# A change to a kernel

A Trainium2 kernel in raw Bass. Each change is traced through the code before it is run; then its result is given, and at the end why.

## The inputs

From the reference program:

~~~python
kernel_name = 'mk_adaln_ffn_d1_seqx_r4_a2b83c'
_drawn_inputs = setup_inputs
def setup_inputs(seed: int=0):
    np.random.seed(seed)
    _w = jnp.asarray
    def _rec_inputs():
        import jax
        import jax.numpy as jnp
        _rk = jax.random.key(seed)
        x = -7.109e-05 + 0.9999 * jax.random.normal(jax.random.fold_in(_rk, 1), (32, 64, 512), jnp.float32)
        _lenS = 64 - jax.random.randint(jax.random.fold_in(_rk, 7), (32,), 0, max(1, 64 // 4) + 1, jnp.int32)
        _lenS2 = 64 - jax.random.randint(jax.random.fold_in(_rk, 8), (32,), 0, max(1, 64 // 4) + 1, jnp.int32)
        itok_B_1_198 = jax.random.randint(jax.random.fold_in(_rk, 11), (32,), 1, 199, jnp.int32)
        return (x, itok_B_1_198)
    x, itok_B_1_198 = _rec_inputs()
    def _L0_cond_setup():
        import jax, jax.numpy as jnp
        import numpy as np
        B, C, T = (128, 64, 512)
        S, D = (200, 64)
        key = jax.random.key(seed)
        k1, k2, k3 = jax.random.split(key, 3)
        x = jax.random.normal(k1, (B, C, T), dtype=jnp.float32)
        conditions = jax.random.randint(k2, (B,), 0, S, dtype=jnp.int64)
        weights = jax.random.normal(k3, (S, C, D), dtype=jnp.float32) / jnp.sqrt(jnp.float32(C))
        return {'x': x, 'conditions': conditions, 'weights': weights}
    _L0_cond_all = _L0_cond_setup()
    _L0_cond_in = {k: v for k, v in _L0_cond_all.items() if k in ('weights',)}
    del _L0_cond_all
    def _L0_ffn_setup():
        import jax, jax.numpy as jnp
        import numpy as np
        E = 8
        CAPACITY_FACTOR = 1.25
        B, T, H, I = (4, 256, 512, 352)
        key = jax.random.key(seed)
        k0, k1, k2, k3, k4 = jax.random.split(key, 5)
        x = jax.random.normal(k0, (B, T, H), jnp.float32)
        Wr = jax.random.normal(k1, (E, H), jnp.float32) * 0.02
        Wg = jax.random.normal(k2, (E, I, H), jnp.float32) * 0.02
        Wu = jax.random.normal(k3, (E, I, H), jnp.float32) * 0.02
        Wd = jax.random.normal(k4, (E, H, I), jnp.float32) * 0.02
        return {'x': x, 'Wr': Wr, 'Wg': Wg, 'Wu': Wu, 'Wd': Wd}
    _L0_ffn_all = _L0_ffn_setup()
    _L0_ffn_in = {k: v for k, v in _L0_ffn_all.items() if k in ('Wr', 'Wg', 'Wu', 'Wd')}
    del _L0_ffn_all
    return {'x': x, 'itok_B_1_198': itok_B_1_198, 'L0_cond_weights': _L0_cond_in['weights'], 'L0_ffn_Wr': _L0_ffn_in['Wr'], 'L0_ffn_Wg': _L0_ffn_in['Wg'], 'L0_ffn_Wu': _L0_ffn_in['Wu'], 'L0_ffn_Wd': _L0_ffn_in['Wd']}
def setup_inputs(seed=0):
    import zlib
    import numpy as np
    out = dict(_drawn_inputs(seed))
    spreads = {}
    factors = {'L0_cond_weights': 4.589,
     'L0_ffn_Wr': 5.386,
     'L0_ffn_Wg': 4.656,
     'L0_ffn_Wu': 4.544,
     'L0_ffn_Wd': 4.542}
    for name, (base, spread) in spreads.items():
        noise = np.random.default_rng([zlib.crc32(name.encode()), seed]).standard_normal(out[name].shape)
        drawn = base * np.exp(spread * noise) if base else spread * noise
        out[name] = jnp.asarray(drawn.astype(out[name].dtype))
    for name, factor in factors.items():
        out[name] = (out[name] * factor).astype(out[name].dtype)
    return out
~~~

## The kernel

This version passes the check below.

~~~python
from contextlib import ExitStack
import concourse.bass as bass
from concourse import mybir
B, C, D, H = 32, 64, 64, 512
N = B * D
S = 200
E, I = 8, 352
TOP = 2
CAP = int(1.25 * (N * TOP / E))
P = 128
TT = N // P
KH = H // P
KI = (I + P - 1) // P
IP = KI * P
IR = I - (KI - 1) * P
TPE = CAP // P
NT = E * TPE
A = TOP * TT
Q = 32
PLACED = B // 2
CQ = P // PLACED
CP = C // CQ
FAR = 100000
UNIT = [(k * 2 * I, (k + 1) * 2 * I) for k in range(KH)] + [(KH * 2 * I, KH * 2 * I + KI * H)]
NU = len(UNIT)
DOWN = UNIT[-1][0]
WC = UNIT[-1][1]
XR = 4
NM = TT // 2
HALF = TT // 2
AQ = 8
BEFORE_RANKS = 4
EARLY_OUT = 0
HELD = 3
W0_EARLY = 1
LG = ((0, 3), (3, 5), (5, 7), (7, NM))
GATED = 2 * LG[1][1]
EARLY_PAIRS = 2
WARM_UP = 10
KEEP_WARM = 18
PASS = 2 * TPE
FIRST = TPE + 1
PASSES = (NT - FIRST) // PASS
AHEAD = TPE
F32 = mybir.dt.float32
F32R = mybir.dt.float32r
BF16 = mybir.dt.bfloat16
F16 = mybir.dt.float16
I32 = mybir.dt.int32
U32 = mybir.dt.uint32
U16 = mybir.dt.uint16
ALU = mybir.AluOpType
ACT = mybir.ActivationFunctionType
AX = mybir.AxisListType.X
def build(nc, x, cond, wcond, wr, wgu, wd, out):
    xf_dram = nc.dram_tensor("xf_dram", (N, H), F32, kind="Internal").ap()
    gates_dram = nc.dram_tensor("gates_dram", (N, E), F32, kind="Internal").ap()
    ctx = ExitStack()
    with ctx:
        def sb(name, shape, dt=F32):
            return ctx.enter_context(nc.sbuf_tensor(name, shape, dt))
        def pb(name):
            return ctx.enter_context(nc.psum_tensor(name, [P, 512], F32))
        def pb2(name):
            return ctx.enter_context(nc.psum_tensor(name, [P, 2, 512], F32))
        def sem(name):
            return ctx.enter_context(nc.semaphore(name))
        ident = sb("ident", [P, P])
        upper = sb("upper", [P, P], BF16)
        upper_odd = sb("upper_odd", [P, P], BF16)
        ones = sb("ones", [P, P], BF16)
        iota_e = sb("iota_e", [P, E])
        iota_q = sb("iota_q", [P, P, AQ], F16)
        iota_t = sb("iota_t", [P, NT, A], F16)
        number = sb("number", [P, NT, A], F16)
        spare = sb("spare", [P, NT])
        carry = sb("carry", [P, E, A + 1])
        condb = sb("condb", [P, HALF + 1], I32)
        row_i = sb("row_i", [P, 1], I32)
        part_i = sb("part_i", [P, 2], I32)
        part = sb("part", [P, 2])
        cidx = sb("cidx", [P, HALF + 1], U32)
        wq = sb("wq", [P, TT, D])
        wr_sb = sb("wr_sb", [P, KH, Q])
        x_sb = sb("x_sb", [P, TT, H])
        turned_sb = sb("turned_sb", [P, XR, KH, P])
        xrT = sb("xrT", [P, 2, 2 * P])
        xr = sb("xr", [P, TT, E])
        lg = sb("lg", [P, TT, E])
        ex = sb("ex", [P, TT, E])
        sm = sb("sm", [P, TT])
        v8 = sb("v8", [P, TT, 8])
        i8 = sb("i8", [P, TT, 8], U32)
        ohp = sb("ohp", [P, E, A + 1], BF16)
        oh = ohp[:, :, 1:A + 1]
        run = sb("run", [P, E, A + 1])
        more = sb("more", [1, E], U16)
        rk = sb("rk", [P, E, A])
        warm = rk[:, :, :].rearrange("p e a -> p (e a)").bitcast(BF16)
        r1 = sb("r1", [P, A])
        over = sb("over", [P, A])
        slot_f = sb("slot_f", [P, A])
        slot = sb("slot", [P, A], I32)
        slot_i = sb("slot_i", [P, 2, A], I32)
        slot_tp = sb("slot_tp", [P, 2, A], F16)
        pick_t = sb("pick_t", [P, NT, A], F16)
        odd = sb("odd", [P, NT], U32)
        token = sb("token", [P, NT], U32)
        empty = sb("empty", [P, NT])
        src_row = sb("src_row", [P, NT], U32)
        dst_row = sb("dst_row", [P, NT], U32)
        raw = sb("raw", [P, WC])
        whi = sb("whi", [P, 2, WC], F32R)
        wlo = sb("wlo", [P, 2, WC], F32R)
        xhi = sb("xhi", [P, 3, H], F32R)
        xlo = sb("xlo", [P, 3, H], F32R)
        g_sb = sb("g_sb", [P, I])
        h_sb = sb("h_sb", [P, IP])
        hhi = sb("hhi", [P, 3, IP], F32R)
        hlo = sb("hlo", [P, 3, IP], F32R)
        tiles = sb("tiles", [P, TT * H])
        gate = sb("gate", [P, TT, E])
        gate_g = sb("gate_g", [P, TPE, E])
        xf_sb = tiles[:, :].rearrange("p (j h) -> p j h", h=H)
        xg = tiles[:, 0:TPE * H].rearrange("p (t h) -> p t h", h=H)
        y_sb = tiles[:, TPE * H:TPE * 2 * H].rearrange("p (t h) -> p t h", h=H)
        wsel_sb = tiles[:, TT * H - CP * D:TT * H]
        pick_p = (turned_sb[:, :, :, :].rearrange("p r k c -> p (r k c)").bitcast(F16)
                  .rearrange("p (g q a) -> p g q a", q=P, a=AQ))
        low_banks = [pb(f"bank{n}") for n in range(4)]
        ps_lg = pb2("bank4_5")
        ps_last = pb2("bank6_7")
        bank = low_banks + [ps_lg[:, 0, :], ps_lg[:, 1, :], ps_last[:, 0, :], ps_last[:, 1, :]]
        ps_tT = ps_xf = bank[0:XR]
        ps_xrT, ps_xr = bank[6:8]
        ps_total = bank[6][:, 0:E * (A + 1)]
        ps_slot = bank[6][:, 512 - NT:512]
        ps_rank = bank[7][:, 0:E * A]
        ps_hT, ps_xT, ps_y = bank[7], bank[2], bank[0:2]
        consts = sem("consts")
        CONSTS = 17
        IDENT = 3
        RANKS = 12
        pad_ok = sem("pad_ok")
        warm_clear = sem("warm_clear")
        cond_in = sem("cond_in")
        wr_in = sem("wr_in")
        x_in = [sem(f"x_in{m}") for m in range(NM)]
        part_ok = sem("part_ok")
        cidx_ok = sem("cidx_ok")
        wsel_in = sem("wsel_in")
        row_in = [sem(f"row_in{g}") for g in range(len(LG) - 1)]
        placed = [sem(f"placed{g}") for g in range(1, len(LG))]
        tT_ps = sem("tT_ps")
        tT_act_ok = sem("tT_act_ok")
        tT_dve_ok = sem("tT_dve_ok")
        xrT_ps = sem("xrT_ps")
        xrT_ok = sem("xrT_ok")
        xr_ps = sem("xr_ps")
        xr_ok = sem("xr_ok")
        lg_ps = sem("lg_ps")
        top_ok = sem("top_ok")
        sub_ok = sem("sub_ok")
        gates_ok = sem("gates_ok")
        ex_ok = sem("ex_ok")
        route = sem("route")
        xf_ps = sem("xf_ps")
        xf_ok = sem("xf_ok")
        xf_out = sem("xf_out")
        gates_out = sem("gates_out")
        oh_ok = sem("oh_ok")
        rank_ps = sem("rank_ps")
        more_ok = sem("more_ok")
        slot_ok = sem("slot_ok")
        what_ok = sem("what_ok")
        pick_ok = sem("pick_ok")
        oh_clear = sem("oh_clear")
        slot_ps = sem("slot_ps")
        lists_ok = sem("lists_ok")
        out_init = sem("out_init")
        raw_in = [sem(f"raw_in{u}") for u in range(NU)]
        whi_ok = sem("whi_ok")
        wlo0_ok = sem("wlo0_ok")
        wlo_ok = sem("wlo_ok")
        gate_in = [sem(f"gate_in{t}") for t in range(TPE)]
        xg_in = [sem(f"xg_in{t}") for t in range(TPE)]
        xT_ps = sem("xT_ps")
        xhi_ok = sem("xhi_ok")
        xlo_ok = sem("xlo_ok")
        gu_ps = sem("gu_ps")
        silu_warm = sem("silu_warm")
        silu_ok = sem("silu_ok")
        h_ok = sem("h_ok")
        hT_ps = sem("hT_ps")
        hhi_ok = sem("hhi_ok")
        hlo_ok = sem("hlo_ok")
        y_ps = sem("y_ps")
        y_ok = sem("y_ok")
        y_out = [sem(f"y_out{t}") for t in range(TPE)]
        block = ctx.enter_context(nc.Block())
        x_t = x.rearrange("(j p) h -> p j h", p=P)
        xf_t = xf_dram.rearrange("(j p) h -> p j h", p=P)
        out_t = out[0:N, :].rearrange("(j p) h -> p j h", p=P)
        TURN_DVE = [1, 2, 5, 6, 9]
        TURN_ACT = [j for j in range(TT) if j not in TURN_DVE]
        def group_of(j):
            return [g for g, (a, b) in enumerate(LG) if a * 2 <= j < b * 2][0]
        def lg_view(a, b):
            banks, first = (ps_lg, 0) if b <= LG[2][1] * 2 else (ps_last, LG[3][0] * 2)
            return (banks[:, :, (a - first) // 2 * E:(b - first) // 2 * E]
                    .rearrange("p o (j e) -> p j o e", e=E))
        def lg_of(j):
            return lg_view(j // 2 * 2, j // 2 * 2 + 2)[:, 0, j % 2, :]
        def tile(i, s):
            return i * PASS + s
        def known(i, s):
            return tile(i, s) if isinstance(i, int) else FIRST
        def expert(i, s):
            return i * (PASS // TPE) + s // TPE
        def half_of(s):
            return (s // TPE) % 2
        def gate_up_banks(i, s):
            return bank[3:5] if known(i, s) == 1 else bank[5:7]
        def x_buffer(s):
            return 2 if s % TPE == TPE - 1 else s % TPE % 2
        def passed_over(eng, i, s, full, short):
            more_there = eng.value_load(more[0:1, bass.ds(expert(i, s), 1)])
            with eng.If(more_there > 0):
                full()
            with eng.Else():
                short()
        def over_slots(eng, step):
            def steps(i, s):
                if s % TPE < TPE - 2:
                    step(i, s, 1)
                elif s % TPE == TPE - 2:
                    def both():
                        step(i, s, 1)
                        step(i, s + 1, 1)
                    passed_over(eng, i, s, both, lambda: step(i, s, 2))
            for s in range(FIRST):
                steps(0, s)
            with eng.Fori(0, PASSES) as i:
                for s in range(FIRST, FIRST + PASS):
                    steps(i, s)
            for s in range(FIRST, NT - PASS * PASSES):
                steps(PASSES, s)
        def tile_before(eng, i, s, do):
            if s % TPE == 0:
                passed_over(eng, i, s - 1, lambda: do(i, s - 1, 1), lambda: do(i, s - 2, 2))
            else:
                do(i, s - 1, 1)
        @block.sync
        def _(sp):
            def load_x(m):
                js = slice(m * 2, m * 2 + 2)
                sp.dma_start(x_sb[:, js, :], x_t[:, js, :]).then_inc(x_in[m], 16)
            sp.dma_start(condb[:, :], cond[:, :]).then_inc(cond_in, 16)
            load_x(0)
            load_x(1)
            sp.dma_start(wr_sb[:, :, :], wr[:, :, :]).then_inc(wr_in, 16)
            for m in range(2, NM):
                load_x(m)
            def place(j):
                sp.dma_start(wq[:, j, :], wsel_sb[(j - HALF) * 2 * CQ:(j - HALF + 1) * 2 * CQ, :]
                             .rearrange("q (c d) -> q c d", d=D)).then_inc(placed[group_of(j) - 1], 16)
            sp.wait_ge(wsel_in, 16)
            for j in range(HALF, TT):
                place(j)
            def load_unit(e, u):
                a, b = UNIT[u]
                if u < KH:
                    sp.dma_start(raw[:, a:b], wgu[bass.ds(e, 1), u * P:(u + 1) * P, :]
                                 .rearrange("o p i -> (o p) i")).then_inc(raw_in[u], 16)
                else:
                    full = (KI - 1) * P
                    sp.dma_start(raw[:, a:a + (KI - 1) * H].rearrange("p (c h) -> p c h", c=KI - 1),
                                 wd[bass.ds(e, 1), 0:full, :]
                                 .rearrange("o (c p) h -> p (o c) h", p=P)).then_inc(raw_in[u], 16)
                    sp.dma_start(raw[0:IR, a + (KI - 1) * H:b], wd[bass.ds(e, 1), full:I, :]
                                 .rearrange("o p h -> (o p) h")).then_inc(raw_in[u], 16)
            sp.wait_ge(pad_ok, 1)
            for u in range(KH):
                load_unit(0, u)
            def init_out(q):
                for m in range(q * XR // 2, (q + 1) * XR // 2):
                    sp.wait_ge(x_in[m], 16)
                sp.dma_start(out_t[:, q * XR:(q + 1) * XR, :],
                             x_sb[:, q * XR:(q + 1) * XR, :]).then_inc(out_init, 16)
            for q in range(EARLY_OUT):
                init_out(q)
            for m in range(NM - 1):
                sp.wait_ge(xf_ok, m * 2 + 2)
                sp.dma_start(xf_t[:, m * 2:m * 2 + 2, :],
                             xf_sb[:, m * 2:m * 2 + 2, :]).then_inc(xf_out, 16)
            for j in range(TT - 2, TT):
                sp.wait_ge(xf_ok, j + 1)
                sp.dma_start(xf_t[:, j:j + 1, :], xf_sb[:, j:j + 1, :]).then_inc(xf_out, 16)
            sp.wait_ge(gates_ok, 2)
            sp.dma_start(gates_dram.rearrange("(j p) e -> p j e", p=P),
                         gate[:, :, :]).then_inc(gates_out, 16)
            load_unit(0, KH)
            sp.wait_ge(xg_in[0], 16)
            for u in range(NU):
                sp.wait_ge(wlo0_ok, u + 1)
                load_unit(1, u)
            for t in range(AHEAD):
                sp.wait_ge(xg_in[t], 16)
            for q in range(EARLY_OUT, TT // XR):
                init_out(q)
            sp.dma_start(out[N:N + CAP, :].rearrange("(t p) h -> p t h", p=P),
                         x_sb[:, 0:TPE, :]).then_inc(out_init, 16)
            with sp.Fori(2, E) as e:
                for u in range(NU):
                    sp.wait_ge(wlo_ok, (e - 2) * NU + u + 1)
                    load_unit(e, u)
            for t in range(TPE):
                sp.wait_ge(y_out[t], 16 * E)
        @block.gpsimd
        def _(pool):
            nc.gpsimd.iota(row_i[:, :], [[0, 1]], base=0,
                           channel_multiplier=1).then_inc(consts, 1)
            nc.gpsimd.memset(ident[:, :], 0.0).then_inc(consts, 1)
            pool.wait_ge(consts, 2)
            nc.gpsimd.affine_select(out=ident[:, :], in_=ident[:, :], compare_op=ALU.not_equal,
                                    fill=1.0, base=0, pattern=[[-1, P]],
                                    channel_multiplier=1).then_inc(consts, 1)
            pool.wait_ge(cidx_ok, 2)
            nc.gpsimd.indirect_dma_start(
                out=wsel_sb[:, :], out_offset=None,
                in_=wcond.rearrange("(r c) d -> r (c d)", c=CP),
                in_offset=bass.IndirectOffsetOnAxis(ap=cidx[:, HALF:HALF + 1], axis=0),
            ).then_inc(wsel_in, 16)
            for j in range(HALF):
                nc.gpsimd.indirect_dma_start(
                    out=wq[:, j, :], out_offset=None, in_=wcond[:, :],
                    in_offset=bass.IndirectOffsetOnAxis(ap=cidx[:, j:j + 1], axis=0),
                ).then_inc(row_in[group_of(j)], 16)
            nc.gpsimd.memset(ones[:, :], 1.0).then_inc(consts, 1)
            nc.gpsimd.memset(upper[:, :], 1.0).then_inc(consts, 1)
            pool.wait_ge(consts, IDENT + 2)
            nc.gpsimd.affine_select(out=upper[:, :], in_=upper[:, :], compare_op=ALU.is_ge,
                                    fill=0.0, base=0, pattern=[[1, P]],
                                    channel_multiplier=-1).then_inc(consts, 1)
            nc.gpsimd.iota(iota_e[:, :], [[1, E]], base=0, channel_multiplier=0,
                           allow_small_or_imprecise_dtypes=True).then_inc(consts, 1)
            nc.gpsimd.memset(carry[:, :, :], 1.0).then_inc(consts, 1)
            pool.wait_ge(consts, IDENT + 5)
            nc.gpsimd.tensor_copy(upper_odd[:, :], upper[:, :]).then_inc(consts, 1)
            nc.gpsimd.memset(carry[:, :, 0:1], 0.0).then_inc(consts, 1)
            pool.wait_ge(consts, IDENT + 7)
            nc.gpsimd.memset(upper_odd[0:C, C:P], 0.0).then_inc(consts, 1)
            pool.wait_ge(consts, RANKS - 1)
            nc.gpsimd.memset(upper_odd[C:P, 0:C], 1.0).then_inc(consts, 1)
            pool.wait_ge(consts, RANKS)
            for t, pattern, base, step in (
                    (iota_t[:, :, :], [[1, NT], [0, A]], 0, 0),
                    (number[:, :, :], [[0, NT], [0, TOP], [P, TT]], 1, 1),
                    (iota_q[:, :, :], [[1, P], [0, AQ]], 0, 0),
                    (spare[:, :], [[0, E], [P, TPE]], N, 1)):
                nc.gpsimd.iota(t, pattern, base=base, channel_multiplier=step,
                               allow_small_or_imprecise_dtypes=True).then_inc(consts, 1)
            nc.gpsimd.memset(h_sb[:, I:IP], 0.0).then_inc(consts, 1)
            pool.wait_ge(lists_ok, 1)
            pool.wait_ge(xf_out, 16 * (TT // 2 + 1))
            def gather(n):
                if n >= TPE:
                    pool.wait_ge(xT_ps, n - TPE + 1)
                nc.gpsimd.indirect_dma_start(
                    out=xg[:, n % TPE, :], out_offset=None, in_=xf_dram[:, :],
                    in_offset=bass.IndirectOffsetOnAxis(ap=src_row[:, n:n + 1], axis=0),
                ).then_inc(xg_in[n % TPE], 16)
            def gather_gates(n):
                if n >= TPE:
                    pool.wait_ge(y_ok, n - TPE + 1)
                nc.gpsimd.indirect_dma_start(
                    out=gate_g[:, n % TPE, :], out_offset=None, in_=gates_dram[:, :],
                    in_offset=bass.IndirectOffsetOnAxis(ap=src_row[:, n:n + 1], axis=0),
                ).then_inc(gate_in[n % TPE], 16)
            def scatter(n):
                if n % TPE == 0 and n > 0:
                    for q in range(TPE):
                        pool.wait_ge(y_out[q], 16 * (n // TPE))
                pool.wait_ge(y_ok, n + 1)
                nc.gpsimd.indirect_dma_start(
                    out=out[:, :], in_=y_sb[:, n % TPE, :], in_offset=None,
                    out_offset=bass.IndirectOffsetOnAxis(ap=dst_row[:, n:n + 1], axis=0),
                    compute_op=ALU.add,
                ).then_inc(y_out[n % TPE], 16)
            for n in range(AHEAD):
                gather(n)
            pool.wait_ge(gates_out, 16)
            for n in range(AHEAD):
                gather_gates(n)
            pool.wait_ge(lists_ok, 2)
            for n in range(NT):
                if n + AHEAD < NT:
                    gather(n + AHEAD)
                    gather_gates(n + AHEAD)
                if n == HELD:
                    pool.wait_ge(out_init, 16 * (TT // XR + 1))
                if n >= HELD:
                    for scattered in range(0 if n == HELD else n, n + 1):
                        scatter(scattered)
        @block.scalar
        def _(act):
            def xf_copy(n, s):
                act.wait_ge(xf_ps, n + 1)
                nc.scalar.activation(xf_sb[:, bass.ds(n, 1), 0:H], ps_xf[s][:, :].unsqueeze(1),
                                     ACT.Copy).then_inc(xf_ok, 1)
            for j in TURN_ACT:
                act.wait_ge(tT_ps, j + 1)
                if j >= XR:
                    act.wait_ge(xrT_ps, j // 2 - 1)
                nc.scalar.activation(turned_sb[:, j % XR, :, :],
                                     ps_tT[j % XR][:, :].rearrange("p (k c) -> p k c", k=KH),
                                     ACT.Copy).then_inc(tT_act_ok, 1)
            def w_high(u, half, e):
                a, b = UNIT[u]
                act.wait_ge(raw_in[u], (e + 1) * (16 if u < KH else 32))
                nc.scalar.activation(whi[:, half, a:b], raw[:, a:b], ACT.Copy).then_inc(whi_ok, 1)
            def exps(h):
                act.wait_ge(sub_ok, (1, 3)[h])
                js = (slice(0, GATED), slice(GATED, TT))[h]
                nc.scalar.activation(ex[:, js, :], lg[:, js, :], ACT.Exp).then_inc(ex_ok, 1)
            for n in range(2):
                xf_copy(n, n)
            exps(0)
            for n in range(2, XR):
                xf_copy(n, n)
            for u in range(W0_EARLY):
                w_high(u, 0, 0)
            for n in range(XR, XR + 2):
                xf_copy(n, n - XR)
            exps(1)
            for n in range(XR + 2, 2 * XR):
                xf_copy(n, n - XR)
            with act.Fori(2, TT // XR) as i:
                for s in range(XR):
                    xf_copy(i * XR + s, s)
            for u in range(W0_EARLY, KH):
                w_high(u, 0, 0)
            def x_high(i, s, n):
                act.wait_ge(xT_ps, tile(i, s) + 1)
                nc.scalar.activation(xhi[:, x_buffer(s), :], ps_xT[:, :],
                                     ACT.Copy).then_inc(xhi_ok, n)
            def next_w_high(i, s):
                if 1 <= known(i, s) <= NT - TPE:
                    w_high((s - 1) % NU, ((s - 1) // NU + 1) % 2, expert(i, s - 1) + 1)
            def y_scale(i, s, n):
                act.wait_ge(y_ps, tile(i, s) + 1)
                if known(i, s) >= TPE:
                    act.wait_ge(y_out[s % TPE], expert(i, s) * 16)
                act.wait_ge(gate_in[s % TPE], (expert(i, s) + 1) * 16)
                gates = gate_g[:, s % TPE, bass.ds(expert(i, s), 1)]
                nc.scalar.activation(y_sb[:, s % TPE, :], ps_y[s % 2][:, :], ACT.Copy,
                                     scale=gates).then_inc(y_ok, n)
            def step(i, s, n):
                if known(i, s) + n < NT:
                    x_high(i, s + n, n)
                act.wait_ge(gu_ps, tile(i, s) + 1)
                nc.scalar.activation(g_sb[:, :], gate_up_banks(i, s)[0][:, 0:I],
                                     ACT.Silu).then_inc(silu_ok, n)
                for t in range(s, s + n):
                    next_w_high(i, t)
                act.wait_ge(hT_ps, tile(i, s) + 1)
                nc.scalar.activation(hhi[:, x_buffer(s), :], ps_hT[:, 0:IP],
                                     ACT.Copy).then_inc(hhi_ok, n)
                if known(i, s) > 0:
                    tile_before(act, i, s, y_scale)
            act.wait_ge(consts, IDENT)
            nc.scalar.activation(g_sb[:, 0:1], ident[:, 0:1], ACT.Silu).then_inc(silu_warm, 1)
            x_high(0, 0, 1)
            w_high(KH, 0, 0)
            act.wait_ge(silu_warm, 1)
            act.wait_ge(more_ok, 1)
            over_slots(act, step)
            tile_before(act, PASSES, NT - PASS * PASSES, y_scale)
        @block.vector
        def _(dve):
            nc.vector.memset(warm[:, :], 0.0).then_inc(warm_clear, 1)
            dve.wait_ge(consts, 1)
            nc.vector.tensor_scalar(part_i[:, 0:1], row_i[:, :], CQ - 1, None,
                                    ALU.bitwise_and).then_inc(part_ok, 1)
            nc.vector.tensor_scalar(part_i[:, 1:2], row_i[:, :], C - 1, None,
                                    ALU.bitwise_and).then_inc(part_ok, 1)
            dve.wait_ge(part_ok, 2)
            nc.vector.tensor_copy(part[:, :], part_i[:, :]).then_inc(part_ok, 1)
            dve.wait_ge(part_ok, 3)
            dve.wait_ge(cond_in, 16)
            nc.vector.tensor_scalar(cidx[:, HALF:], condb[:, HALF:], float(CQ), part[:, 0:1],
                                    ALU.mult, ALU.add).then_inc(cidx_ok, 1)
            nc.vector.tensor_scalar(cidx[:, 0:HALF], condb[:, 0:HALF], float(C), part[:, 1:2],
                                    ALU.mult, ALU.add).then_inc(cidx_ok, 1)
            nc.vector.memset(ohp[:, :, 0:1], 0.0).then_inc(oh_clear, 1)
            nc.vector.memset(raw[IR:P, DOWN + (KI - 1) * H:WC], 0.0).then_inc(pad_ok, 1)
            chain = [0]
            def link(ins):
                chain[0] += 1
                ins.then_inc(route, 1)
                dve.wait_ge(route, chain[0])
            def turn_copy(j):
                dve.wait_ge(tT_ps, j + 1)
                if j >= XR:
                    dve.wait_ge(xrT_ps, j // 2 - 1)
                nc.vector.tensor_copy(
                    turned_sb[:, j % XR, :, :],
                    ps_tT[j % XR][:, :].rearrange("p (k c) -> p k c", k=KH)).then_inc(tT_dve_ok, 1)
            def xrT_copy(m):
                dve.wait_ge(xrT_ps, m + 1)
                nc.vector.tensor_copy(xrT[:, m % 2, :], ps_xrT[:, 0:2 * P]).then_inc(xrT_ok, 1)
            def xr_sum(m):
                dve.wait_ge(xr_ps, m + 1)
                parts = ps_xr[:, 0:2 * P].rearrange("p (j k c) -> p j c k", j=2, k=KH)
                nc.vector.reduce_sum(xr[:, m * 2:m * 2 + 2, :], parts[:, :, 0:E, :],
                                     AX).then_inc(xr_ok, 1)
            def top_two(g):
                dve.wait_ge(lg_ps, g + 1)
                tiles_of = range(LG[g][0] * 2, LG[g][1] * 2)
                for j in tiles_of:
                    last = nc.vector.max(v8[:, j, :], lg_of(j))
                link(last)
                for j in tiles_of:
                    last = nc.vector.max_index(i8[:, j, :], v8[:, j, :], lg_of(j))
                last.then_inc(top_ok, 1)
                dve.wait_ge(top_ok, g + 1)
            top = i8[:, :, 0:TOP].rearrange("p j c -> p c j")
            def one_hot(h):
                js = slice(h * HALF, (h + 1) * HALF)
                wide = [P, E, TOP, HALF]
                nc.vector.tensor_tensor(
                    oh.rearrange("p e (c j) -> p e c j", c=TOP)[:, :, :, js],
                    iota_e[:, :].unsqueeze(2).unsqueeze(3).broadcast_to(wide),
                    top[:, :, js].unsqueeze(1).broadcast_to(wide),
                    ALU.is_equal).then_inc(oh_ok, 1)
            for m in range(NM):
                for j in TURN_DVE:
                    if j // 2 == m:
                        turn_copy(j)
                if m >= 1:
                    xrT_copy(m - 1)
                if m >= 2:
                    xr_sum(m - 2)
                if m in (6, 7):
                    top_two(m - 6)
            def subtract(a, b):
                nc.vector.tensor_tensor(lg[:, a:b, :].rearrange("p (j o) e -> p j o e", o=2),
                                        lg_view(a, b),
                                        v8[:, a:b, 0:1].rearrange("p (j o) e -> p j o e", o=2)
                                        .broadcast_to([P, (b - a) // 2, 2, E]),
                                        ALU.subtract).then_inc(sub_ok, 1)
            def gates(h):
                a, b = ((0, GATED), (GATED, TT))[h]
                dve.wait_ge(ex_ok, h + 1)
                link(nc.vector.reduce_sum(sm[:, a:b], ex[:, a:b, :], AX))
                link(nc.vector.reciprocal(sm[:, a:b], sm[:, a:b]))
                nc.vector.tensor_tensor(gate[:, a:b, :], ex[:, a:b, :],
                                        sm[:, a:b].unsqueeze(2).broadcast_to([P, b - a, E]),
                                        ALU.mult).then_inc(gates_ok, 1)
            subtract(0, GATED)
            xrT_copy(NM - 1)
            xr_sum(NM - 2)
            gates(0)
            xr_sum(NM - 1)
            dve.wait_ge(consts, RANKS)
            one_hot(0)
            top_two(2)
            top_two(3)
            subtract(GATED, LG[3][0] * 2)
            subtract(LG[3][0] * 2, TT)
            one_hot(1)
            gates(1)
            dve.wait_ge(oh_ok, 2)
            dve.wait_ge(rank_ps, 1)
            dve.wait_ge(consts, CONSTS)
            within = ps_rank.rearrange("p (e a) -> p e a", e=E)
            def flat(t):
                return t[:, :, :].rearrange("p e a -> p (e a)")
            link(nc.vector.tensor_tensor_scan(flat(run), flat(carry),
                                              ps_total, 0.0,
                                              ALU.mult, ALU.add))
            link(nc.vector.tensor_tensor(rk[:, :, :], run[:, :, 0:A], within, ALU.add))
            link(nc.vector.tensor_tensor(rk[:, :, :], rk[:, :, :], oh, ALU.mult))
            link(nc.vector.reduce_sum(r1[:, :], rk[:, :, :].rearrange("p e a -> p a e"), AX))
            nc.vector.tensor_scalar(over[:, :], r1[:, :], float(CAP), float(FAR),
                                    ALU.is_gt, ALU.mult)
            link(nc.vector.scalar_tensor_tensor(
                slot_f[:, :].rearrange("p (c j) -> p c j", c=TOP), top, float(CAP),
                r1[:, :].rearrange("p (c j) -> p c j", c=TOP), ALU.mult, ALU.add))
            link(nc.vector.scalar_tensor_tensor(slot[:, :], over[:, :], -1.0, slot_f[:, :],
                                                ALU.add, ALU.add))
            nc.vector.tensor_scalar(slot_i[:, 0, :], slot[:, :], P.bit_length() - 1, None,
                                    ALU.arith_shift_right)
            link(nc.vector.tensor_scalar(slot_i[:, 1, :], slot[:, :], P - 1, None, ALU.bitwise_and))
            nc.vector.tensor_copy(slot_tp[:, :, :], slot_i[:, :, :]).then_inc(slot_ok, 1)
            dve.wait_ge(slot_ok, 1)
            wide = [P, NT, A]
            link(nc.vector.tensor_tensor(pick_t[:, :, :], iota_t[:, :, :],
                                         slot_tp[:, 0, :].unsqueeze(1).broadcast_to(wide),
                                         ALU.is_equal))
            nc.vector.tensor_tensor(pick_t[:, :, :], pick_t[:, :, :], number[:, :, :],
                                    ALU.mult).then_inc(what_ok, 1)
            for q in range(A // AQ):
                nc.vector.tensor_tensor(
                    pick_p[:, q, :, :], iota_q[:, :, :],
                    slot_tp[:, 1, q * AQ:(q + 1) * AQ].unsqueeze(1).broadcast_to([P, P, AQ]),
                    ALU.is_equal).then_inc(pick_ok, 1)
            nc.vector.tensor_scalar(more[:, :].unsqueeze(2), run[0:1, :, A:A + 1],
                                    -float((TPE - 1) * P), 0.0,
                                    ALU.add, ALU.max).then_inc(more_ok, 1)
            def w0_low(u):
                a, b = UNIT[u]
                dve.wait_ge(whi_ok, u + 1)
                nc.vector.tensor_tensor(wlo[:, 0, a:b], raw[:, a:b], whi[:, 0, a:b].bitcast(F32),
                                        ALU.subtract).then_inc(wlo0_ok, 1)
            for u in range(W0_EARLY):
                w0_low(u)
            dve.wait_ge(slot_ps, 1)
            got = ps_slot
            nc.vector.tensor_scalar(src_row[:, :], got, -1.0, 0.0, ALU.add,
                                    ALU.max).then_inc(lists_ok, 1)
            nc.vector.scalar_tensor_tensor(empty[:, :], got, 0.0, spare[:, :], ALU.is_equal,
                                           ALU.mult)
            dve.wait_ge(lists_ok, 1)
            link(nc.vector.tensor_scalar(odd[:, :], src_row[:, :], 1, C, ALU.logical_shift_right,
                                         ALU.bitwise_and))
            link(nc.vector.tensor_tensor(token[:, :], src_row[:, :], odd[:, :], ALU.bitwise_xor))
            nc.vector.tensor_tensor(dst_row[:, :], token[:, :], empty[:, :],
                                    ALU.add).then_inc(lists_ok, 1)
            for u in range(W0_EARLY, KH):
                w0_low(u)
            def x_low(i, s, n):
                b = x_buffer(s)
                dve.wait_ge(xhi_ok, tile(i, s) + 1)
                nc.vector.tensor_tensor(xlo[:, b, :], ps_xT[:, :], xhi[:, b, :].bitcast(F32),
                                        ALU.subtract).then_inc(xlo_ok, n)
            def next_w_low(i, s):
                if 1 <= known(i, s) <= NT - TPE:
                    a, b = UNIT[(s - 1) % NU]
                    half = ((s - 1) // NU + 1) % 2
                    dve.wait_ge(whi_ok, tile(i, s) + NU)
                    nc.vector.tensor_tensor(wlo[:, half, a:b], raw[:, a:b],
                                            whi[:, half, a:b].bitcast(F32),
                                            ALU.subtract).then_inc(wlo_ok, 1)
            def step(i, s, n):
                if known(i, s) + n < NT:
                    x_low(i, s + n, n)
                dve.wait_ge(silu_ok, tile(i, s) + 1)
                nc.vector.tensor_tensor(h_sb[:, 0:I], g_sb[:, :], gate_up_banks(i, s)[1][:, 0:I],
                                        ALU.mult).then_inc(h_ok, n)
                for t in range(s, s + n):
                    next_w_low(i, t)
                dve.wait_ge(hhi_ok, tile(i, s) + 1)
                b = x_buffer(s)
                nc.vector.tensor_tensor(hlo[:, b, :], ps_hT[:, 0:IP], hhi[:, b, :].bitcast(F32),
                                        ALU.subtract).then_inc(hlo_ok, n)
            x_low(0, 0, 1)
            w0_low(KH)
            over_slots(dve, step)
        @block.tensor
        def _(pe):
            def turned(j):
                if j in TURN_ACT:
                    pe.wait_ge(tT_act_ok, TURN_ACT.index(j) + 1)
                else:
                    pe.wait_ge(tT_dve_ok, TURN_DVE.index(j) + 1)
            def x_tile_turn(j):
                pe.wait_ge(x_in[j // 2], 16)
                if j >= XR:
                    turned(j - XR)
                for k in range(KH):
                    last = nc.tensor.transpose(ps_tT[j % XR][:, k * P:(k + 1) * P],
                                               x_sb[:, j, k * P:(k + 1) * P], ident[:, :])
                last.then_inc(tT_ps, 1)
            def router(m):
                for j in (m * 2, m * 2 + 1):
                    turned(j)
                if m >= 1:
                    pe.wait_ge(xrT_ok, m)
                r = m * 2 % XR
                for k in range(KH):
                    last = nc.tensor.matmul(ps_xrT[k * Q:(k + 1) * Q, 0:2 * P]
                                            .rearrange("q (j c) -> q j c", j=2), wr_sb[:, k, :],
                                            turned_sb[:, r:r + 2, k, :], start=True, stop=True)
                last.then_inc(xrT_ps, 1)
            def turn(m):
                pe.wait_ge(xrT_ok, m + 1)
                if m >= 1:
                    pe.wait_ge(xr_ok, m)
                for j in range(2):
                    last = nc.tensor.transpose(ps_xr[:, j * P:(j + 1) * P],
                                               xrT[:, m % 2, j * P:(j + 1) * P], ident[:, :])
                last.then_inc(xr_ps, 1)
            def quadrants(j):
                low, high = slice(0, C), slice(C, P)
                return ((low, low), (high, high)) if j % 2 == 0 else ((low, high), (high, low))
            def logits(g):
                by_rows = [j for j in range(HALF) if group_of(j) == g]
                by_place = [j for j in range(HALF, TT) if group_of(j) == g]
                if by_rows:
                    pe.wait_ge(row_in[g], 16 * len(by_rows))
                if by_place:
                    pe.wait_ge(placed[g - 1], 16 * len(by_place))
                if 0 < g < 3:
                    pe.wait_ge(top_ok, g)
                for j in range(LG[g][0] * 2, LG[g][1] * 2):
                    pe.wait_ge(xr_ok, j // 2 + 1)
                    for rows, cols in quadrants(j):
                        last = nc.tensor.matmul(lg_of(j)[cols, :], wq[rows, j, :], xr[rows, j, :],
                                                start=True, stop=True)
                last.then_inc(lg_ps, 1)
            def condition(j):
                if j >= XR:
                    pe.wait_ge(xf_ok, j - XR + 2)
                for q in (0, 1):
                    for n in (j, j + 1):
                        rows, cols = quadrants(n)[q]
                        last = nc.tensor.matmul(ps_xf[n % XR][cols, :], wq[rows, n, :],
                                                x_sb[rows, n, :], start=True, stop=True)
                last.then_inc(xf_ps, 2)
            pe.wait_ge(warm_clear, 1)
            for _ in range(WARM_UP):
                nc.tensor.matmul(bank[4], warm[:, 0:P], warm[:, :], start=True, stop=True)
            pe.wait_ge(consts, IDENT)
            for m in range(NM):
                x_tile_turn(m * 2)
                x_tile_turn(m * 2 + 1)
                if m == 1:
                    pe.wait_ge(wr_in, 16)
                if m >= 1:
                    router(m - 1)
                if m >= 2:
                    turn(m - 2)
                if m in (6, 7):
                    logits(m - 6)
            condition(0)
            router(NM - 1)
            turn(NM - 2)
            condition(2)
            turn(NM - 1)
            logits(2)
            logits(3)
            after = EARLY_PAIRS * 2 + BEFORE_RANKS
            for j in range(EARLY_PAIRS * 2, after, 2):
                condition(j)
            pe.wait_ge(consts, RANKS)
            pe.wait_ge(oh_ok, 2)
            pe.wait_ge(oh_clear, 1)
            o = ohp[:, :, :].rearrange("p e a -> p (e a)")
            nc.tensor.matmul(ps_total, ones[:, :], o, start=True, stop=True)
            within = ps_rank.rearrange("p (e a) -> p e a", e=E)
            for o_j, left in enumerate((upper, upper_odd)):
                last = nc.tensor.matmul(within[:, :, o_j::2], left[:, :], oh[:, :, o_j::2],
                                        start=True, stop=True)
            last.then_inc(rank_ps, 1)
            for j in range(after, TT, 2):
                condition(j)
            pe.wait_ge(consts, CONSTS)
            pe.wait_ge(what_ok, 1)
            for a in range(A):
                if a % AQ == 0:
                    pe.wait_ge(pick_ok, a // AQ + 1)
                last = nc.tensor.matmul(ps_slot, pick_p[:, a // AQ, :, a % AQ], pick_t[:, :, a],
                                        start=(a == 0), stop=(a == A - 1))
            last.then_inc(slot_ps, 1)
            for _ in range(KEEP_WARM):
                nc.tensor.matmul(ps_hT[:, :], iota_q[:, 0:P // AQ, :]
                                 .rearrange("p q a -> p (q a)"),
                                 iota_q[:, 0:H // AQ, :].rearrange("p q a -> p (q a)"),
                                 start=True, stop=True)
            pe.wait_ge(xf_ok, TT)
            def x_turn(i, s, n):
                pe.wait_ge(xg_in[s % TPE], (expert(i, s) + 1) * 16)
                if known(i, s) > 0:
                    pe.wait_ge(xlo_ok, tile(i, s) - n + 1)
                for k in range(KH):
                    last = nc.tensor.transpose(ps_xT[:, k * P:(k + 1) * P],
                                               xg[:, s % TPE, k * P:(k + 1) * P], ident[:, :])
                last.then_inc(xT_ps, n)
            def gate_up(i, s, n, ks):
                half, b = half_of(s), x_buffer(s)
                ps_gate, ps_up = gate_up_banks(i, s)
                for left, rights in ((xhi, (whi, wlo)), (xlo, (whi,))):
                    if 0 in ks:
                        pe.wait_ge(xhi_ok if left is xhi else xlo_ok, tile(i, s) + 1)
                    for k in ks:
                        g, u = UNIT[k][0], UNIT[k][0] + I
                        c = slice(k * P, (k + 1) * P)
                        for right in rights:
                            for ps, o in ((ps_gate, g), (ps_up, u)):
                                last = nc.tensor.matmul(
                                    ps[:, 0:I], left[:, b, c], right[:, half, o:o + I],
                                    start=(k == 0 and left is xhi and right is whi),
                                    stop=(k == KH - 1 and left is xlo))
                if KH - 1 in ks:
                    last.then_inc(gu_ps, n)
            def down(i, s, n, cs):
                half, b = half_of(s), x_buffer(s)
                if 0 in cs:
                    pe.wait_ge(hlo_ok, tile(i, s) + 1)
                    if known(i, s) == 0:
                        pe.wait_ge(wlo0_ok, NU)
                    elif s % TPE == 0:
                        pe.wait_ge(wlo_ok, tile(i, s))
                    if known(i, s) > 1:
                        pe.wait_ge(y_ok, tile(i, s) - 1)
                for c in cs:
                    o = DOWN + c * H
                    for q, (left, right) in enumerate(((hhi, whi), (hhi, wlo), (hlo, whi))):
                        last = nc.tensor.matmul(ps_y[s % 2][:, :], left[:, b, c * P:(c + 1) * P],
                                                right[:, half, o:o + H],
                                                start=(c == 0 and q == 0),
                                                stop=(c == KI - 1 and q == 2))
                if KI - 1 in cs:
                    last.then_inc(y_ps, n)
            def turn_h(i, s, n):
                pe.wait_ge(h_ok, tile(i, s) + 1)
                for c in range(KI):
                    last = nc.tensor.transpose(ps_hT[:, c * P:(c + 1) * P],
                                               h_sb[:, c * P:(c + 1) * P], ident[:, :])
                last.then_inc(hT_ps, n)
            def step(i, s, n):
                if known(i, s) == 0:
                    pe.wait_ge(wlo0_ok, KH)
                elif s % TPE == 0:
                    pe.wait_ge(wlo_ok, tile(i, s) - NU + 2)
                if known(i, s) != 1:
                    gate_up(i, s, n, (0, 1))
                if known(i, s) + n < NT:
                    x_turn(i, s + n, n)
                if s % TPE == 0 and known(i, s) > 0:
                    pe.wait_ge(wlo_ok, tile(i, s) - 1)
                gate_up(i, s, n, (2, 3))
                if known(i, s) == 0:
                    gate_up(i, s + 1, n, (0, 1))
                    turn_h(i, s, n)
                else:
                    def around(i_down, s_down, n_down):
                        down(i_down, s_down, n_down, range(KI - 1))
                        turn_h(i, s, n)
                        down(i_down, s_down, n_down, (KI - 1,))
                    tile_before(pe, i, s, around)
            def whole_down(i, s, n):
                down(i, s, n, range(KI))
            pe.wait_ge(more_ok, 1)
            x_turn(0, 0, 1)
            over_slots(pe, step)
            tile_before(pe, PASSES, NT - PASS * PASSES, whole_down)
def kernel(x, itok_B_1_198, L0_cond_weights, L0_ffn_Wr, L0_ffn_Wg, L0_ffn_Wu, L0_ffn_Wd):
    import numpy as np
    import concourse.bacc as bacc
    from concourse.bass_utils import run_bass_kernel_spmd
    arrays = {
        "x": np.asarray(x).reshape(B * C, H),
        "cond": np.concatenate([
            np.repeat(np.asarray(itok_B_1_198).reshape(TT, 2)[0:HALF].T, C, axis=0),
            np.repeat(np.asarray(itok_B_1_198).reshape(B, 1)[B - PLACED:], CQ, axis=0)], axis=1),
        "wcond": np.asarray(L0_cond_weights).reshape(S * C, D),
        "wr": np.pad(np.asarray(L0_ffn_Wr).T.reshape(KH, P, E).transpose(1, 0, 2),
                     ((0, 0), (0, 0), (0, Q - E))),
        "wgu": np.concatenate([np.asarray(w).transpose(0, 2, 1) for w in (L0_ffn_Wg, L0_ffn_Wu)],
                              axis=2),
        "wd": np.asarray(L0_ffn_Wd).transpose(0, 2, 1),
    }
    arrays = {name: np.ascontiguousarray(a) for name, a in arrays.items()}
    nc = bacc.Bacc("TRN2", target_bir_lowering=False, num_devices=1)
    ins = [nc.dram_tensor(name, a.shape, mybir.dt.from_np(a.dtype), kind="ExternalInput").ap()
           for name, a in arrays.items()]
    out = nc.dram_tensor("out", (N + CAP, H), F32, kind="ExternalOutput").ap()
    build(nc, *ins, out)
    r = run_bass_kernel_spmd(nc, [arrays], core_ids=[0])
    return r.results[0]["out"][0:N].reshape(B, C, H)
~~~

## The check

Each version is built for the chip and then run in the instruction-level simulator with its race detector on. The run must end, and the outputs must be finite and agree with the reference within bounds. A version can fail by a data race, a semaphore race, a deadlock, NaN or inf, wrong values, a read of memory that it has not written, or a refusal by the build. The simulator fills memory that was never written with NaN and refuses most reads of bytes that still belong to an earlier tile.

## Change 1, to the kernel above

~~~diff
--- before.py
+++ after.py
@@ -34,10 +34,9 @@
 HELD = 3
 W0_EARLY = 1
 LG = ((0, 3), (3, 5), (5, 7), (7, NM))
-GATED = 2 * LG[1][1]
 EARLY_PAIRS = 2
 WARM_UP = 10
-KEEP_WARM = 18
+KEEP_WARM = 13
 PASS = 2 * TPE
 FIRST = TPE + 1
 PASSES = (NT - FIRST) // PASS
@@ -280,7 +279,7 @@
                     sp.dma_start(raw[0:IR, a + (KI - 1) * H:b], wd[bass.ds(e, 1), full:I, :]
                                  .rearrange("o p h -> (o p) h")).then_inc(raw_in[u], 16)
             sp.wait_ge(pad_ok, 1)
-            for u in range(KH):
+            for u in range(NU):
                 load_unit(0, u)
             def init_out(q):
                 for m in range(q * XR // 2, (q + 1) * XR // 2):
@@ -296,11 +295,10 @@
             for j in range(TT - 2, TT):
                 sp.wait_ge(xf_ok, j + 1)
                 sp.dma_start(xf_t[:, j:j + 1, :], xf_sb[:, j:j + 1, :]).then_inc(xf_out, 16)
-            sp.wait_ge(gates_ok, 2)
+            sp.wait_ge(xg_in[0], 16)
+            sp.wait_ge(gates_ok, 1)
             sp.dma_start(gates_dram.rearrange("(j p) e -> p j e", p=P),
                          gate[:, :, :]).then_inc(gates_out, 16)
-            load_unit(0, KH)
-            sp.wait_ge(xg_in[0], 16)
             for u in range(NU):
                 sp.wait_ge(wlo0_ok, u + 1)
                 load_unit(1, u)
@@ -419,25 +417,15 @@
                 a, b = UNIT[u]
                 act.wait_ge(raw_in[u], (e + 1) * (16 if u < KH else 32))
                 nc.scalar.activation(whi[:, half, a:b], raw[:, a:b], ACT.Copy).then_inc(whi_ok, 1)
-            def exps(h):
-                act.wait_ge(sub_ok, (1, 3)[h])
-                js = (slice(0, GATED), slice(GATED, TT))[h]
-                nc.scalar.activation(ex[:, js, :], lg[:, js, :], ACT.Exp).then_inc(ex_ok, 1)
-            for n in range(2):
+            for n in range(XR):
                 xf_copy(n, n)
-            exps(0)
-            for n in range(2, XR):
-                xf_copy(n, n)
+            with act.Fori(1, TT // XR) as i:
+                for s in range(XR):
+                    xf_copy(i * XR + s, s)
             for u in range(W0_EARLY):
                 w_high(u, 0, 0)
-            for n in range(XR, XR + 2):
-                xf_copy(n, n - XR)
-            exps(1)
-            for n in range(XR + 2, 2 * XR):
-                xf_copy(n, n - XR)
-            with act.Fori(2, TT // XR) as i:
-                for s in range(XR):
-                    xf_copy(i * XR + s, s)
+            act.wait_ge(sub_ok, 2)
+            nc.scalar.activation(ex[:, :, :], lg[:, :, :], ACT.Exp).then_inc(ex_ok, 1)
             for u in range(W0_EARLY, KH):
                 w_high(u, 0, 0)
             def x_high(i, s, n):
@@ -549,27 +537,23 @@
                                         v8[:, a:b, 0:1].rearrange("p (j o) e -> p j o e", o=2)
                                         .broadcast_to([P, (b - a) // 2, 2, E]),
                                         ALU.subtract).then_inc(sub_ok, 1)
-            def gates(h):
-                a, b = ((0, GATED), (GATED, TT))[h]
-                dve.wait_ge(ex_ok, h + 1)
-                link(nc.vector.reduce_sum(sm[:, a:b], ex[:, a:b, :], AX))
-                link(nc.vector.reciprocal(sm[:, a:b], sm[:, a:b]))
-                nc.vector.tensor_tensor(gate[:, a:b, :], ex[:, a:b, :],
-                                        sm[:, a:b].unsqueeze(2).broadcast_to([P, b - a, E]),
+            def gates():
+                dve.wait_ge(ex_ok, 1)
+                link(nc.vector.reduce_sum(sm[:, :], ex[:, :, :], AX))
+                link(nc.vector.reciprocal(sm[:, :], sm[:, :]))
+                nc.vector.tensor_tensor(gate[:, :, :], ex[:, :, :],
+                                        sm[:, :].unsqueeze(2).broadcast_to([P, TT, E]),
                                         ALU.mult).then_inc(gates_ok, 1)
-            subtract(0, GATED)
+            dve.wait_ge(consts, RANKS)
+            one_hot(0)
             xrT_copy(NM - 1)
             xr_sum(NM - 2)
-            gates(0)
             xr_sum(NM - 1)
-            dve.wait_ge(consts, RANKS)
-            one_hot(0)
             top_two(2)
             top_two(3)
-            subtract(GATED, LG[3][0] * 2)
             subtract(LG[3][0] * 2, TT)
             one_hot(1)
-            gates(1)
+            subtract(0, LG[3][0] * 2)
             dve.wait_ge(oh_ok, 2)
             dve.wait_ge(rank_ps, 1)
             dve.wait_ge(consts, CONSTS)
@@ -629,6 +613,7 @@
                                     ALU.add).then_inc(lists_ok, 1)
             for u in range(W0_EARLY, KH):
                 w0_low(u)
+            gates()
             def x_low(i, s, n):
                 b = x_buffer(s)
                 dve.wait_ge(xhi_ok, tile(i, s) + 1)
@@ -733,10 +718,10 @@
                     turn(m - 2)
                 if m in (6, 7):
                     logits(m - 6)
-            condition(0)
+            for j in range(0, EARLY_PAIRS * 2, 2):
+                condition(j)
             router(NM - 1)
             turn(NM - 2)
-            condition(2)
             turn(NM - 1)
             logits(2)
             logits(3)
~~~

### Trace

1. Hunks in order.
 - Constants: `GATED` is removed; `KEEP_WARM` goes from 18 to 13 (matmuls into `ps_hT`, bank 7).
 - SP: unit 4 (`KH`) of expert 0 loads with units 0 to 3 into `raw`, `raw_in[4]`.
 - SP: `xg_in[0]` is now awaited before the gates store, and `gates_ok` is awaited at 1.
 - ACT: all 16 `xf_copy` run first, then `w_high(0)`, then one `Exp` over `ex` behind `sub_ok` 2.
 - DVE: `gates()` becomes one block on `sm`, `ex`, `gate`; `one_hot(0)` moves earlier; there are two `subtract` calls instead of three, the second after `one_hot(1)`.
 - DVE: `gates()` runs after the `w0_low` loop.
 - PE: `condition(0)` and `condition(2)` both run before `router(NM - 1)`; they write `ps_xf`, banks 0 to 3.

2. Constants. `GATED` was used in `exps`, `gates` and `subtract`, and all of those uses are gone or replaced. Fewer warm-up matmuls only shorten a dead write to bank 7. Closed.

3. Early load of unit 4. Is the pad of `raw` ordered before it? `sp.wait_ge(pad_ok, 1)` stands before the loop, and the DMA writes rows 0 to `IR` of the last block while the memset writes rows `IR` to 127. The region has no other earlier user. `w_high(KH, 0, 0)` still waits `raw_in[4]` at 32, which the two DMAs supply. The next load of this unit waits `wlo0_ok` 5. Closed.

4. SP waits: can they form a cycle? `xg_in[0]` at 16 comes from `gather(0)`, which needs `lists_ok` 1 and `xf_out` 16*9. SP issues 7 + 2 = 9 stores before that wait. Pool issues the five row gathers before it waits `gates_out`. `gates_ok` 1 needs DVE `gates()`, which needs `ex_ok`, hence `sub_ok` 2. DVE's preceding `w0_low(1..3)` need `whi_ok` up to 4: ACT supplies `w_high(0)`, the Exp, then `w_high(1..3)`, none of them needing SP past this point. No cycle.

5. ACT order. The Fori runs i = 1, 2, 3, so `xf_copy` covers n = 4 to 15 in order; with 0 to 3 that is 16. PE's `condition(8..14)` follow `rank_ps`, which needs `oh_ok` 2, and DVE reaches `one_hot(1)` without needing ACT's Exp. `w_high(0)` then comes after `xf_copy(15)`; DVE's `w0_low(0)` stands after the `more` write, and PE's slot matmuls need only `what_ok` and `pick_ok`, both earlier on DVE. The chain ends.

6. DVE order. `one_hot(0)` reads `i8` for j 0 to 7; `LG` groups 0 and 1 cover j 0 to 9, done by `top_two(0)` and `top_two(1)`, each with a `top_ok` wait. PE `turn(7)` needs `xrT_ok` 8, now behind `one_hot(0)` and `consts` 12. Pool reaches 12 on its own after the condition gathers, so there is only delay.

7. Late `subtract(0, 14)`. `lg_view(0, 14)` has b = 14 <= 14, so it reads banks 4 and 5, columns 0 to 55. It follows `one_hot(1)`, so `oh_ok` 2 does not cover it: may PE overwrite these banks? PE's matmuls after `oh_ok` go to banks 6, 7 and 0 to 3, and banks 4 and 5 return with `gate_up`, behind `more_ok`, which DVE increments after its chain of `route` waits. `subtract(14, 16)`, reading banks 6 and 7, remains ahead of `one_hot(1)` as its guard. `sub_ok` totals 2, and the two calls cover j 0 to 15, so the Exp reads a complete `lg`.

8. `gates()`. The sum and reciprocal go through `link`, so each is waited on before the next reads `sm`. The multiply covers all 16 tiles and increments `gates_ok` to 1, matching SP's wait. Closed.

9. PE hunk: who last used banks 0 to 3? `ps_tT = ps_xf = bank[0:XR]`. The last transposes are j = 12, 13, 14, 15 into banks 0, 1, 2, 3, at m = 6 and m = 7. Their readers are the `turned_sb` copies. `TURN_DVE` is [1, 2, 5, 6, 9], so tiles 12 to 15 are copied by ACT, incrementing `tT_act_ok`.

10. `condition(0)` writes banks 0 and 1. Have the copies of 12 and 13 been awaited? In trip m = 7, `router(6)` runs `turned(12)` and `turned(13)`. Yes; those banks are free.

11. `condition(2)` writes `ps_xf[2]` and `ps_xf[3]`. Its only wait is `if j >= XR`, false for j = 2. Have the copies of 14 and 15 been awaited? `turned(14)` and `turned(15)` occur in `router(7)`, which formerly stood before `condition(2)` and now stands after it.

12. Does another PE wait imply them? After `x_tile_turn(15)` in trip 7, PE waits: `turned(12)`, `turned(13)` and `xrT_ok` 6 (`router(6)`); `xrT_ok` 6 and `xr_ok` 5 (`turn(5)`); `placed[0]`, `row_in[1]`, `top_ok` 1 and `xr_ok` up to 5 (`logits(1)`). The DVE events are `xrT_copy(5)`, `xr_sum(4)` and `top_two(0)`; none waits on ACT's copies 14 or 15, and DVE does not copy those tiles. The place and row DMAs do not involve them either. ACT's `tT_act_ok` values for 14 and 15 are the last two, above what `turned(13)` requires.

13. Consequence: ACT may still be reading bank 2 or 3 (`ps_tT[14 % XR]`, `ps_tT[15 % XR]`) when PE writes the same banks on the same quadrants. The Trainium skill's PSUM page states that TensorE writes and a ScalarE access to one bank and quadrant must be separated by semaphore, since the hardware does not arbitrate. The PE queue keeps the transposes before the condition matmuls, but says nothing of ACT's reads.

14. Later parts of that order: `router(7)` then waits correctly, but for a copy that may have read overwritten columns. `xf_copy(2)` on ACT follows copies 14 and 15 in ACT order, and does not hold PE back.

15. Weighing: the moved SP, ACT and DVE work closes on its waits, and no cycle was found. The single open fault is the unordered write of banks 2 and 3 by `condition(2)` against ACT's copies of tiles 14 and 15. The missing edge exists on every schedule, so the race detector is expected to report a data race before any wrong value matters.

Verdict before the run: it fails with a data race (chance of passing: 4 in 100).

### Result

The version failed with a data race.

~~~text
PsumBankConflict: PSUM bank conflict (core 0): PE WRITE(bank2) and the earlier Activation READ(bank2) both use PSUM bank 2, partitions 0-31, and nothing orders them: the earlier instruction is Activation instruction #10 and engine PE is only synchronized with Activation instructions through #9.
Prior Instruction I-783 : ACT Activation wait:S[xrT_ps]>=6 out=[dt.float32@turned_sb_set+1024:[[2048, 128], [1, 512]]] in=[dt.float32@bank2_set:[[512, 128], [1, 512]], 0, 1, 0] func=ActivationFunctionType.Copy  update:S[tT_act_ok]++1
Current Instruction I-2001 :  PE Matmult out=[dt.float32@bank2_set:[[512, 64], [1, 512]]] in=[dt.float32@x_sb_set+1024:[[8192, 64], [1, 512]], dt.float32@wq_set+128:[[1024, 64], [1, 64]]] start_tensor_calc=True stop_tensor_calc=True tile_size=(64, 64) tile_position=(0, 0) 
~~~

## Trying a fix

Steps 11 to 13 found it. Activation instruction #10 is the copy of tile 14 (14 // 2 - 1 = 6), and I-2001 is `condition(2)`; PE has waited only through #9, tile 13. Tile 15 needs the same wait on `tT_act_ok` for bank 3.

~~~diff
--- before.py
+++ after.py
@@ -720,4 +720,6 @@
                     logits(m - 6)
             for j in range(0, EARLY_PAIRS * 2, 2):
+                for n in (j, j + 1):
+                    turned(TT - XR + n)
                 condition(j)
             router(NM - 1)
~~~

Before `condition(2)` PE now waits `tT_act_ok` at 10 and 11, so ACT's reads of banks 2 and 3 have ended. Those copies need `tT_ps` 15 and 16 and `xrT_ps` 6, all issued earlier by PE, so no cycle arises. For banks 0 and 1 the waits only repeat. The remaining risk is a fault hidden in the moved gates, the late subtract or the new SP order; their waits close when recounted, so passing is likely. Chance of passing: 91 in 100.

The patched version passed the check.

The pass confirms that the missing edge was the fault and that no second fault trips the check; the patched version was not run on a chip. The patch cures it: both copies end before either bank is overwritten. It gives up the overlap of `condition(2)` with those copies, and the waits before `condition(0)` are redundant. Alternatively, `condition(2)` could return behind `router(NM - 1)`, undoing that line. No hunk was tested alone.

## Why change 1 failed

The deciding rule comes from the message and the Trainium skill's PSUM page: accesses by different engines to one bank and quadrant need a semaphore between them. Before the change, `router(NM - 1)` stood ahead of `condition(2)`, and its `turned` waits guarded the aliased banks. By that page a chip raises `PSUM_COLLISION` with wrong data if the two overlap, and nothing in the failing version prevents that; not run.

The trace in hindsight. The forecast of a data race was right. Steps 11 and 12 decided it and hold, and the reported pair is the bank 2 case of step 13. The patched version keeps the SP, ACT and DVE reordering, so its pass agrees with steps 3 to 8 as far as the simulator goes: the early load of unit 4, the `xg_in[0]` and `gates_ok` waits, the late `subtract`, and the single `gates()`. They passed together, and none was tested alone. Step 5 is too narrow in one clause: besides `what_ok` and `pick_ok`, PE's slot matmuls wait for `consts` at `CONSTS`, and in the PE queue they follow `condition(8)` to `condition(14)`, which wait for `xf_ok`. Pool supplies the first and ACT's `xf_copy` calls the second, neither of them behind `w_high(0)`, so its conclusion stands.

To carry over. When a TensorE write is moved ahead of another PE block, list the waits inside that block and check whether one of them was the only guard between another engine's access, read or write, to the same PSUM bank and quadrant and the moved write.
